# A change to a kernel

A Trainium2 kernel in Tile for eight cores. Each change is traced through the code before it is run; then its result is given, and at the end why.

## The inputs

From the reference program:

~~~python
kernel_name = 'mk_macaron_d1_jaxref_r8_b4aebe'
~~~

The reference program's inputs, by name, type and shape, before any split over the cores:

~~~text
L0_attn_x: bfloat16 [4, 1024, 128]
L0_attn_qkv_w: bfloat16 [384, 128]
L0_attn_qkv_b: bfloat16 [384]
L0_attn_out_w: bfloat16 [128, 128]
L0_attn_out_b: bfloat16 [128]
L0_ffn_ws1: bfloat16 [128, 128]
L0_ffn_bs1: bfloat16 [128]
L0_ffn_ws2: bfloat16 [128, 128]
L0_ffn_bs2: bfloat16 [128]
L0_ffn_We1: bfloat16 [31, 128, 128]
L0_ffn_Be1: bfloat16 [31, 128]
L0_ffn_We2: bfloat16 [31, 128, 128]
L0_ffn_Be2: bfloat16 [31, 128]
L0_ffn_Wr: bfloat16 [128, 31]
L0_ffn_br: bfloat16 [31]
~~~

## The kernel

This version passes the check below. Parts that the changes do not touch are left out, as marked.

~~~python
import ml_dtypes
import numpy as np
import concourse.bass as bass
from concourse import mybir
F32 = mybir.dt.float32
BF = mybir.dt.bfloat16
AF = mybir.ActivationFunctionType
ALU = mybir.AluOpType
AX = mybir.AxisListType
P = 128
NQ = 4
# ... lines 12 to 46 stand in the diff
            d.succ.append(o)
        o.ndep = len(o.deps)
# ... lines 49 to 70 stand in the diff
                if free[e] > t:
# ... lines 72 to 88 stand in the diff
                    if o.acq:
                        s = [x for x in slots[o.acq] if x is not None]
                        if not s:
                            continue
                        if min(s) > t:
                            nxt.append(min(s))
# ... lines 95 to 104 stand in the diff
                    i = min(
                        (i for i in range(len(L)) if L[i] is not None),
# ... lines 107 to 135 stand in the diff
    x = ins["L0_attn_x"]
    out = outs[0][:]
    cb_np, w_np = _consts()
    cb_d = nc.inline_tensor(cb_np)
    w_d = nc.inline_tensor(w_np)
    with (
        tc.sbuf_pool(name="const", bufs=1) as cp,
        tc.sbuf_pool(name="work", bufs=4) as wp,
        tc.tile_pool(name="dram", bufs=4, space=bass.MemoryType.DRAM) as drp,
        tc.psum_pool(name="ph", bufs=3) as php,
        tc.psum_pool(name="pacc", bufs=2) as pap,
        tc.psum_pool(name="pm", bufs=3) as pmp,
    ):
        S = Sched({"ph": 3, "acc": 2, "pm": 3})
        T = {}
# ... lines 151 to 184 stand in the diff
        E = cp.tile([P, NQ, 8, 9], F32, name="E")
        oE = cp.tile([P, NQ, 8, P], BF, name="oE")
        x1 = [cp.tile([P, P], F32, name=f"x1_{q}") for q in range(NQ)]
        x2 = [cp.tile([P, P], F32, name=f"x2_{q}") for q in range(NQ)]
        x3 = [cp.tile([P, P], BF, name=f"x3_{q}") for q in range(NQ)]
        def dma(dst, src, nbytes, run, deps=(), bias=0, q="SP"):
            rate = 0.344 if run >= 512 else 0.18
            if q == "SP":
                return S.add(
                    "SP", 370, lambda: nc.sync.dma_start(out=dst, in_=src), deps,
# ... lines 195 to 244 stand in the diff
            e0, e1 = 8 * g, min(8 * g + 8, 31)
            d_w2.append(
# ... lines 247 to 290 stand in the diff
                W2[:, 31, :], ws2r[:], 0.5, 1.0, ALU.mult, ALU.mult
            ),
            [d_ws2],
        )
        def center(dst, src, bias, n, deps, eng, prio=0):
            box = {}
            def mm():
# ... lines 298 to 321 stand in the diff
            T["pw"] = p = pm(BF)
# ... lines 323 to 342 stand in the diff
                "DVE", 70,
                lambda: nc.vector.tensor_scalar(ve[:], mv[:, 1:2], EPS, None, ALU.add),
                [a], bias=bias,
            )
            a = S.add(
                "POOL", 505,
                lambda: nc.gpsimd.tensor_tensor(rs[:], ve[:], mhalf[:], ALU.pow),
                [a, k_c], bias=bias,
            )
            k_xn = a = S.add(
                "DVE", 256,
                lambda: nc.vector.tensor_scalar(
                    xn[:], xin, mv[:, 0:1], rs[:], ALU.subtract, ALU.mult
                ),
# ... lines 357 to 476 stand in the diff
                        in_=T[key + "d"][c0:c1, :]
                        .unsqueeze(0)
                        .to_broadcast([P, c1 - c0, P]),
# ... lines 480 to 486 stand in the diff
            for g in range(8):
                def l1(g=g):
                    T[key, g] = ph = php.tile([P, 512], F32, name="ph")
                    for k in range(4):
                        nc.tensor.matmul(
# ... lines 492 to 498 stand in the diff
                        h[:].rearrange("p e t -> p (e t)"), T[key, g][:], AF.Gelu
# ... lines 500 to 514 stand in the diff
                k_h.append(a)
            prev = None
            for j, g in enumerate(L2ORDER):
                def l2(g=g, j=j):
                    if j == 0:
                        T[key + "a"] = acc = pap.tile([P, P], F32, name="acc")
                        nc.tensor.matmul(acc[:], gT[:], B2[:], start=True, stop=False)
                    acc = T[key + "a"]
                    h = T[key, "h", g]
                    for k in range(4):
                        nc.tensor.matmul(
                            acc[:], h[:, k, :], W2[:, 4 * g + k, :],
                            start=False, stop=(j == 7 and k == 3),
                        )
                deps = [k_h[g], prev, d_w2[g // 2]]
                if j == 0:
                    deps += [k_gT, d_B2, d_bs2]
# ... lines 532 to 539 stand in the diff
                lambda: nc.vector.tensor_tensor(
                    x_out, T[key + "a"][:], xr[:], ALU.add
                ),
                [prev, k_xr], rel="acc", bias=bias,
# ... lines 544 to 550 stand in the diff
                    xb[:], T[key][:, 0:P], C, None, ALU.add
                ),
                [k_tr], rel="pm", bias=bias,
            )
            qk = wp.tile([P, 2, P], BF, name="qk" + key, bufs=1)
            qx = wp.tile([P, 4, P], BF, name="qx" + key, bufs=1)
            kt = wp.tile([P, P], BF, name="kt" + key, bufs=1)
            va = vaug[q]
            def mv():
                T[key + "v"] = p = pm()
# ... lines 561 to 574 stand in the diff
                lambda: nc.vector.tensor_scalar(
                    kt[:], T[key + "v"][:, 0:P], 0.0, 1e-6, ALU.max, ALU.add
                ),
                [k_v, k_va], rel="pm", bias=bias,
            )
            def mqk():
                T[key + "k"] = p = pm()
                nc.tensor.matmul(p[:, 0:P], qkvc[:, 0:P], xb[:], start=True, stop=True)
                nc.tensor.matmul(
# ... lines 584 to 590 stand in the diff
                    qk[:].rearrange("p a t -> p (a t)"), T[key + "k"][:, 0:256],
                    0.0, 1e-6, ALU.max, ALU.add,
                ),
                [a], rel="pm", bias=bias,
            )
            k_qx = S.add(
                "POOL", 1107,
                lambda: nc.gpsimd.tensor_tensor(
                    qx[:], qk[:, 0:1, :].to_broadcast([P, 4, P]), qmask, ALU.mult
                ),
# ... lines 601 to 631 stand in the diff
                    E[:, q, :, :], sc[:], remote_sem=cc.sems[q],
                    repeat="R p f -> S p R f",
                )
                cc.wait_inc(cc.sems[q], 16, acquire=[E[:, q, :, :]])
            a = S.add("POOL", 60, send, [a], extra=1500, bias=bias)
            a = S.add(
                "DVE", 144,
                lambda: nc.vector.tensor_tensor(
                    pe[:], E[:, q, :, :].rearrange("p r e -> p e r"),
                    wsel[:].unsqueeze(1).to_broadcast([P, 9, 8]), ALU.mult,
                ),
                [a, d_ws], bias=bias,
            )
            a = S.add(
                "DVE", 144,
# ... lines 647 to 649 left out
            k_sp = S.add(
                "DVE", 219,
                lambda: nc.vector.tensor_tensor(
                    sp[:], bd9, pc[:].unsqueeze(1).to_broadcast([P, 16, 9]), ALU.mult
                ),
# ... lines 655 to 695 stand in the diff
            oT = wp.tile([P, P], BF, name="oT" + key, bufs=1)
            avv = lambda: T[key + "o"][:, 0:144].rearrange("p (h e) -> p h e", e=9)
            a = S.add(
                "DVE", 85,
# ... lines 700 to 704 left out
            a = S.add(
                "DVE", 150, lambda: nc.vector.reciprocal(rd[:], den[:]), [a], bias=bias
            )
            a = S.add(
                "DVE", 202,
                lambda: nc.vector.tensor_tensor(
                    o[:], avv()[:, :, 0:8], rd[:].to_broadcast([P, 16, 8]), ALU.mult
                ),
                [a], rel="pm", bias=bias,
            )
            def otr():
                T[key + "t"] = p = pm(BF)
# ... lines 717 to 723 stand in the diff
            )
            def proj():
# ... lines 726 to 732 stand in the diff
                [a], rel="pm", bias=bias,
            )
        def finish(q, dep, cc, bias):
            def send():
                cc.remote_dma_broadcast_einops(
                    oE[:, q, :, :], x3[q][:], remote_sem=cc.sems[NQ + q],
                    repeat="R p f -> S p R f",
                )
                cc.wait_inc(cc.sems[NQ + q], 16, acquire=[oE[:, q, :, :]])
            a = S.add("POOL", 60, send, [dep], extra=2000, bias=bias)
            S.add(
                "SP", 370,
# ... lines 745 to 747 left out
                [a], dma=1456, bias=bias,
            )
        with (
            tc.collective(
                replica_groups=[list(range(8))], shared_outs=[E[:], oE[:]], sems=2 * NQ
            ) as cc,
# ... lines 754 to 763 stand in the diff
~~~

## The check

Each version is built for the chip and then run in the instruction-level simulator with its race detector on. The run must end, and the outputs must be finite and agree with the reference within bounds. A version can fail by a data race, a semaphore race, a deadlock, NaN or inf, wrong values, a read of memory that it has not written, or a refusal by the build. The simulator fills memory that was never written with NaN and refuses most reads of bytes that still belong to an earlier tile. Tile gives a tile its slot at its first write; tiles of one tag take their slots in the order in which the code first writes them, while other ready work may be reordered; a deadlock over slots is found when the kernel is built. The race detector takes semaphore waits and drains, with what follows from them, as order. Queue order serves between TensorE's matmuls and transposes, except in the row-tile case below; on another engine it does not order a compute instruction's write after an earlier compute instruction's read, whatever the distance. It also counts as data races, when nothing orders them, two engines on one PSUM bank and 32-partition quadrant, reads included; two matmuls from different row tiles of one tiling mode into one bank and quadrant; and two Pool instructions in which different Q7 cores both read or both write the same 16 partitions, the cores being counted from each operand's start partition. A wait on an engine's compute instruction covers its earlier compute instructions. Most reads of SBUF or PSUM bytes last written under another tensor's name are refused, padding included.

## Change 1, to the kernel above

~~~diff
--- before.py
+++ after.py
@@ -12,35 +12,40 @@
 NE = 32
 C = 0.5
 EPS = 1e-5
-NEG = -1.0e30
 def input_shard_spec():
     return {"L0_attn_x": (None, ("core_a", "core_b", "hbm"), None)}
 def _consts():
     s = np.arange(P)
-    neg = np.where(s[:, None] > s[None, :], NEG, 0.0).astype(np.float32)
+    tri = (s[:, None] % 64 <= s[None, :64]).astype(np.float32)
     bd = (np.arange(P)[:, None] // 8 == np.arange(16)[None, :]).astype(np.float32)
     bd9 = np.repeat(bd[:, :, None], 9, axis=2).reshape(P, 144)
     qm = ((np.arange(P)[:, None] % 32) // 8 == np.arange(4)[None, :]).astype(np.float32)
     qm = np.repeat(qm[:, :, None], P, axis=2).reshape(P, 512)
-    cb = np.concatenate([np.tile(neg, (1, 4)), bd9, qm], axis=1)
+    cb = np.concatenate([bd9, np.tile(tri, (1, 8)), qm], axis=1)
     w = np.zeros((8, 8), np.float32)
     for core in range(8):
         w[core, :core] = 1.0
     return cb.astype(ml_dtypes.bfloat16), w
 class Op:
     __slots__ = (
-        "eng", "dur", "fn", "deps", "acq", "rel", "extra", "dma", "bias",
+        "eng", "dur", "fn", "deps", "acq", "rel", "extra", "dma", "bias", "mm",
         "cp", "succ", "end", "ndep", "idx", "start",
     )
 class Sched:
     LAT = {"PE": 200, "DVE": 150, "ACT": 165, "POOL": 80, "SP": 0}
+    SELF = {"PE": 0, "DVE": 127, "ACT": 120, "POOL": 120, "SP": 0}
+    TICK, PHASE, ENTRY = 3413, 1449, 3060
     def __init__(self, caps):
         self.ops = []
         self.caps = caps
-    def add(self, eng, dur, fn, deps=(), acq=None, rel=None, extra=0, dma=0, bias=0):
+    def add(
+        self, eng, dur, fn, deps=(), acq=None, rel=None, extra=0, dma=0, bias=0, mm=None
+    ):
         o = Op()
         o.eng, o.dur, o.fn, o.acq, o.rel = eng, dur, fn, acq, rel
-        o.extra, o.dma, o.bias = extra, dma, bias
+        o.extra, o.dma, o.bias, o.mm = extra, dma, bias, mm
+        if mm:
+            o.dur = int(sum(m[0] for m in mm) * 0.513)
         o.deps = [d for d in deps if d is not None]
         o.succ, o.end, o.idx, o.start = [], None, len(self.ops), None
         for d in o.deps:
@@ -49,22 +54,39 @@
         self.ops.append(o)
         return o
     def _lat(self, a, b):
-        if a.eng == b.eng:
-            return {"PE": 0, "DVE": 127, "ACT": 120, "POOL": 120, "SP": 0}[a.eng]
-        return self.LAT[a.eng]
+        return self.SELF[a.eng] if a.eng == b.eng else self.LAT[a.eng]
+    def _pe(self, o, t):
+        for n, k, m in o.mm:
+            if (k, m) != self.tile:
+                t += 108
+                self.tile = (k, m)
+            tick = int((t - self.PHASE) // self.TICK)
+            full = self.cols.get(tick - 1, 0) >= self.ENTRY
+            streak = full and self.cols.get(tick - 2, 0) >= self.ENTRY
+            t += max(25, n * (0.513 if streak else (0.437 if full else 0.8334)))
+            tick = int((t - self.PHASE) // self.TICK)
+            self.cols[tick] = self.cols.get(tick, 0) + n * k / 128
+        return t
     def run(self):
+        self.tile, self.cols = (128, 128), {}
         for o in reversed(self.ops):
             t = 0
             for s in o.succ:
                 t = max(t, s.cp + self._lat(o, s))
             o.cp = t + o.dur + o.extra + (o.dma + 1540 if o.dma else 0)
         free = {e: 0 for e in ("PE", "DVE", "ACT", "POOL", "SP")}
+        free["POOL"] = 1000
         dma_free = 0
+        lanes = []
         slots = {k: [0] * v for k, v in self.caps.items()}
-        left = list(self.ops)
+        cand = {e: [] for e in free}
+        nleft = len(self.ops)
+        for o in self.ops:
+            if not o.ndep:
+                cand[o.eng].append((o, 0))
         order = []
         t = 0
-        while left:
+        while nleft:
             started = False
             nxt = []
             for e in free:
@@ -72,17 +94,10 @@
                     nxt.append(free[e])
                     continue
                 best = None
-                for o in left:
-                    if o.eng != e:
-                        continue
-                    r = 0
-                    for d in o.deps:
-                        if d.end is None:
-                            r = None
-                            break
-                        r = max(r, d.end + self._lat(d, o))
-                    if r is None:
-                        continue
+                for c in cand[e]:
+                    o, r = c
+                    if e == "SP" and len(lanes) >= 8:
+                        r = max(r, lanes[-8])
                     if r > t:
                         nxt.append(r)
                         continue
@@ -95,10 +110,11 @@
                             continue
                     k = (o.cp + o.bias, -o.idx)
                     if best is None or k > best[0]:
-                        best = (k, o)
+                        best = (k, c)
                 if best is None:
                     continue
-                o = best[1]
+                o = best[1][0]
+                cand[e].remove(best[1])
                 o.start = t
                 if o.acq:
                     L = slots[o.acq]
@@ -107,29 +123,42 @@
                         key=lambda i: L[i],
                     )
                     L[i] = None
-                o.end = t + o.dur + o.extra
-                free[e] = t + o.dur
+                free[e] = int(self._pe(o, t)) if o.mm else t + o.dur
+                o.end = free[e] + o.extra
                 if o.dma:
-                    dma_free = max(dma_free, t + o.dur + 640) + o.dma
+                    dma_free = max(dma_free, free[e] + 640) + o.dma
                     o.end = dma_free + 900
+                    if e == "SP":
+                        lanes.append(o.end)
                 if o.rel:
                     L = slots[o.rel]
                     L[L.index(None)] = o.end + 150
-                left.remove(o)
+                for s in o.succ:
+                    s.ndep -= 1
+                    if not s.ndep:
+                        cand[s.eng].append(
+                            (s, max(d.end + self._lat(d, s) for d in s.deps))
+                        )
+                nleft -= 1
                 order.append(o)
                 nxt.append(free[e])
                 started = True
-            if left:
+            if nleft and not started:
                 nx = [n for n in nxt if n > t]
-                if not nx:
-                    assert started, "schedule deadlock"
-                    continue
+                assert nx, "schedule deadlock"
                 t = min(nx)
         self.order = order
         return max(o.end for o in order)
     def emit(self):
         for o in self.order:
             o.fn()
+STAG = 4000
+WPRIO = 10000
+SPB = 0
+GCH = ((0, 8), (8, 20), (20, 31))
+PREPDVE = (2, 4, 6)
+POOLG = {(s, q): (2, 5) for s in (1, 2) for q in range(NQ)}
+L2ORDER = [0, 1, 3, 2, 4, 6, 5, 7]
 def kernel(tc, ins, outs):
     nc = tc.nc
     ins = {k: v[:] for k, v in ins.items()}
@@ -151,34 +180,33 @@
         def pm(dt=F32):
             return pmp.tile([P, 512], dt, name="pm" if dt == F32 else "pmb", tag="pm")
         xs = cp.tile([P, NQ, P], BF, name="xs")
-        cb = cp.tile([P, 512 + 144 + 512], BF, name="cb")
+        cb = cp.tile([P, 144 + 512 + 512], BF, name="cb")
         wsel = cp.tile([P, 8], F32, name="wsel")
         W1r = cp.tile([P, NE, P], BF, name="W1r")
         W1 = cp.tile([P, NE, P], BF, name="W1")
         W2 = cp.tile([P, NE, P], BF, name="W2")
         ws2r = cp.tile([P, P], BF, name="ws2r")
-        B2 = cp.tile([NE, P], BF, name="B2")
-        brow = cp.tile([1, NE * P], BF, name="brow")
-        qkvb = cp.tile([1, 384], BF, name="qkvb")
-        outb = cp.tile([1, P], BF, name="outb")
+        B2 = cp.tile([P, P], BF, name="B2")
+        brow = cp.tile([P, NE * P], BF, name="brow")
+        qkvb = cp.tile([P, 384], BF, name="qkvb")
+        outb = cp.tile([P, P], BF, name="outb")
         wr_b = cp.tile([P, 31], BF, name="wr_b")
         wr_f = cp.tile([P, 31], F32, name="wr_f")
-        br_b = cp.tile([1, 31], BF, name="br_b")
+        br_b = cp.tile([P, 32], BF, name="br_b")
         qkvr = cp.tile([P, 3, P], BF, name="qkvr")
         outwr = cp.tile([P, P], BF, name="outwr")
         idf = cp.tile([P, P], F32, name="idf")
         idb = cp.tile([P, P], BF, name="idb")
         cen = cp.tile([P, P], BF, name="cen")
-        invr = cp.tile([1, P], BF, name="invr")
-        oner = cp.tile([1, P], BF, name="oner")
+        invr = cp.tile([P, P], BF, name="invr")
+        oner = cp.tile([P, P], BF, name="oner")
         mhalf = cp.tile([P, 1], F32, name="mhalf")
-        ones31 = cp.tile([P, 31], F32, name="ones31")
         dummy = cp.tile([P, 8], BF, name="dummy")
-        neg_b = cb[:, 0:512]
-        bd9 = cb[:, 512:656].rearrange("p (h e) -> p h e", e=9)
+        bd9 = cb[:, 0:144].rearrange("p (h e) -> p h e", e=9)
+        tri = cb[:, 144:656]
         qmask = cb[:, 656:1168].rearrange("p (i t) -> p i t", t=P)
         vaug = [cp.tile([P, 16, 9], BF, name=f"vaug{q}") for q in range(NQ)]
-        gates = [cp.tile([P, NE], BF, name=f"gates{q}") for q in range(NQ)]
+        gates = [cp.tile([P, P], BF, name=f"gates{q}") for q in range(NQ)]
         qkvT = cp.tile([P, 384], BF, name="qkvT")
         qkvc = cp.tile([P, 384], BF, name="qkvc")
         outT = cp.tile([P, P], BF, name="outT")
@@ -195,50 +223,85 @@
                     dma=max(40, int(nbytes / rate / 1000)), bias=bias,
                 )
             return S.add(
-                "POOL", 1000, lambda: nc.gpsimd.dma_start(out=dst, in_=src), deps,
+                "POOL", 530, lambda: nc.gpsimd.dma_start(out=dst, in_=src), deps,
                 dma=max(40, int(nbytes / rate / 1000)), bias=bias,
             )
         TOP = 10**6
+        def f32(ap):
+            return ap.bitcast(F32)
+        def warm0():
+            nc.vector.memset(oner[:], 1.0)
+        k_one = S.add("DVE", 140, warm0, bias=TOP + 9)
+        def warm():
+            p = pm()
+            for i in range(28):
+                nc.tensor.matmul(p[:, 0:P], oner[:], oner[:], start=True, stop=True)
+        k_warm = S.add(
+            "PE", 0, warm, [k_one], acq="pm", rel="pm", bias=TOP, mm=[(P, P, P)] * 28
+        )
         def consts0():
             nc.gpsimd.memset(idf[:], 0.0)
             nc.gpsimd.affine_select(
                 out=idf[:], in_=idf[:], pattern=[[-1, P]],
                 compare_op=ALU.not_equal, fill=1.0, base=0, channel_multiplier=1,
             )
-        k_id = S.add("POOL", 500, consts0, bias=TOP)
+        k_id = S.add("POOL", 600, consts0, bias=TOP)
+        def zero(eng, ap, dur, bias, e="DVE"):
+            return S.add(e, dur, lambda: eng.memset(ap, 0.0), bias=bias)
+        k_dm = zero(nc.vector, dummy[:], 60, TOP + 8)
+        k_z0 = zero(nc.vector, f32(brow[:, 0:2048]), 1075, TOP + 7)
+        k_z1 = zero(nc.gpsimd, f32(brow[:, 2048:4096]), 1100, TOP - 1, "POOL")
         def consts1():
-            nc.vector.memset(dummy[:], 0.0)
             nc.vector.memset(mhalf[:], -0.5)
-            nc.vector.memset(ones31[:], 1.0)
             nc.vector.memset(invr[:], 1.0 / (P * C))
-            nc.vector.memset(oner[:], 1.0)
-        k_c = S.add("DVE", 400, consts1, bias=TOP)
+            nc.vector.memset(f32(br_b[:]), 0.0)
+        k_c = S.add("DVE", 250, consts1, bias=TOP + 6)
+        def consts3():
+            for t in [B2] + gates:
+                nc.gpsimd.memset(f32(t[:]), 0.0)
+            for t in gates:
+                nc.gpsimd.memset(t[:, 31:32], 0.5)
+            nc.gpsimd.memset(f32(qkvb[:]), 0.0)
+            nc.gpsimd.memset(f32(outb[:]), 0.0)
+            for q in range(NQ):
+                nc.gpsimd.memset(vaug[q][:, :, 8:9], 1.0)
+        k_z2 = S.add("POOL", 1300, consts3, bias=TOP - 5)
         S.add(
             "ACT", 1400,
-            lambda: nc.scalar.activation(dummy[:], dummy[:], AF.Gelu), [k_c], bias=TOP,
+            lambda: nc.scalar.activation(dummy[:], dummy[:], AF.Gelu), [k_dm], bias=TOP,
         )
         def consts2():
             nc.vector.tensor_copy(idb[:], idf[:])
             nc.vector.tensor_scalar(cen[:], idf[:], -1.0 / P, None, ALU.add)
-        k_id2 = S.add("DVE", 300, consts2, [k_id], bias=TOP)
+        k_id2 = S.add("DVE", 350, consts2, [k_id], bias=TOP)
         we1 = ins["L0_ffn_We1"].rearrange("e d i -> d e i")
         we2 = ins["L0_ffn_We2"].rearrange("e i d -> i e d")
         n = TOP
         d_x = dma(xs[:], x.rearrange("b p d -> p b d"), 131072, 256, bias=n)
         d_w1 = [None] * 8
-        d_w1[0] = dma(W1r[:, 0:4, :], we1[:, 0:4, :], 131072, 256, bias=n - 1)
-        d_b1 = dma(
-            brow[:, 0 : 31 * P], ins["L0_ffn_Be1"].flatten().unsqueeze(0), 8000, 512,
-            bias=n - 2,
-        )
-        for g in range(1, 8):
-            e0, e1 = 4 * g, min(4 * g + 4, 31)
-            d_w1[g] = dma(
-                W1r[:, e0:e1, :], we1[:, e0:e1, :], 131072, 256, bias=n - 2 - g
-            )
+        def w1(g0, g1, prio):
+            e0, e1 = 4 * g0, min(4 * g1, 31)
+            d = dma(
+                W1r[:, e0:e1, :], we1[:, e0:e1, :], (e1 - e0) * 32768, 256, bias=prio
+            )
+            for g in range(g0, g1):
+                d_w1[g] = d
+        w1(0, 1, n - 1)
+        be1 = ins["L0_ffn_Be1"].flatten().unsqueeze(0)
+        d_wr = dma(wr_b[:], ins["L0_ffn_Wr"], 8000, 256, bias=n - 2)
+        d_b1a = dma(brow[0:1, 0:2048], be1[:, 0:2048], 4096, 512, [k_z0], bias=n - 3)
+        w1(1, 2, n - 4)
+        d_br = dma(br_b[0:1, 0:31], ins["L0_ffn_br"].unsqueeze(0), 62, 62, [k_c], bias=n - 5)
+        w1(2, 4, n - 6)
+        d_b1b = dma(
+            brow[0:1, 2048 : 31 * P], be1[:, 2048 : 31 * P], 4096, 512, [k_z1], bias=n - 7
+        )
+        w1(4, 6, n - 8)
+        w1(6, 8, n - 9)
         d_ws1 = dma(W1r[:, 31, :], ins["L0_ffn_ws1"], 32768, 256, bias=n - 10)
         d_bs1 = dma(
-            brow[:, 31 * P :], ins["L0_ffn_bs1"].unsqueeze(0), 256, 256, bias=n - 11
+            brow[0:1, 31 * P :], ins["L0_ffn_bs1"].unsqueeze(0), 256, 256, [k_z1],
+            bias=n - 11,
         )
         d_w2 = []
         for g in range(4):
@@ -247,44 +310,33 @@
                 dma(W2[:, e0:e1, :], we2[:, e0:e1, :], 262144, 256, bias=n - 12 - g)
             )
         d_ws2 = dma(ws2r[:], ins["L0_ffn_ws2"], 32768, 256, bias=n - 16)
-        d_wr = dma(wr_b[:], ins["L0_ffn_Wr"], 8000, 256, bias=n - 1, q="POOL")
-        d_br = dma(br_b[:], ins["L0_ffn_br"].unsqueeze(0), 62, 62, bias=n - 2, q="POOL")
-        lo = -10**5
-        d_B2 = dma(B2[0:31, :], ins["L0_ffn_Be2"], 8000, 256, bias=n - 3, q="POOL")
+        lo = 15000
+        d_B2 = dma(B2[0:31, :], ins["L0_ffn_Be2"], 8000, 256, [k_z2], bias=lo, q="POOL")
         d_bs2 = dma(
-            B2[31:32, :], ins["L0_ffn_bs2"].unsqueeze(0), 256, 256, bias=n - 4, q="POOL"
-        )
-        d_cb = dma(cb[:], cb_d[:], 300000, 2048, q="POOL", deps=[d_bs2], bias=lo)
+            B2[31:32, :], ins["L0_ffn_bs2"].unsqueeze(0), 256, 256, [k_z2], bias=lo,
+            q="POOL",
+        )
+        d_cb = dma(cb[:], cb_d[:], 300000, 2048, deps=[d_ws2], bias=lo)
         d_qw = dma(
             qkvr[:], ins["L0_attn_qkv_w"].rearrange("(j f) d -> f j d", f=P),
-            98304, 256, q="POOL", deps=[d_bs2], bias=lo,
+            98304, 256, deps=[d_ws2], bias=lo,
         )
         d_qb = dma(
-            qkvb[:], ins["L0_attn_qkv_b"].unsqueeze(0), 768, 512, q="POOL",
-            deps=[d_bs2], bias=lo,
-        )
-        d_ow = dma(
-            outwr[:], ins["L0_attn_out_w"], 32768, 256, q="POOL", deps=[d_bs2], bias=lo
-        )
+            qkvb[0:1, :], ins["L0_attn_qkv_b"].unsqueeze(0), 768, 512, q="POOL",
+            deps=[d_bs2], bias=lo - 10000,
+        )
+        d_ow = dma(outwr[:], ins["L0_attn_out_w"], 32768, 256, deps=[d_ws2], bias=lo)
         d_ob = dma(
-            outb[:], ins["L0_attn_out_b"].unsqueeze(0), 256, 256, q="POOL",
-            deps=[d_bs2], bias=lo,
+            outb[0:1, :], ins["L0_attn_out_b"].unsqueeze(0), 256, 256, q="POOL",
+            deps=[d_bs2], bias=lo - 10000,
         )
         def load_wsel():
             pid = nc.gpsimd.partition_id()
             nc.gpsimd.dma_start(
                 out=wsel[:], in_=w_d[bass.ds(pid, 1), :].to_broadcast([P, 8])
             )
-        d_ws = S.add("POOL", 2000, load_wsel, [d_bs2], dma=100, bias=lo)
-        def ones_cols():
-            for q in range(NQ):
-                nc.gpsimd.memset(gates[q][:, 31:32], 0.5)
-            for q in range(NQ):
-                nc.gpsimd.memset(vaug[q][:, :, 8:9], 1.0)
-        k_ones = S.add("POOL", 500, ones_cols, bias=n - 5)
-        k_wr = S.add(
-            "DVE", 100, lambda: nc.vector.tensor_copy(wr_f[:], wr_b[:]), [d_wr], bias=TOP
-        )
+        d_ws = S.add("POOL", 2300, load_wsel, [d_bs2], dma=60, bias=lo - 10000)
+        k_wr = S.add("DVE", 100, lambda: nc.vector.tensor_copy(wr_f[:], wr_b[:]), [d_wr])
         k_ws2 = S.add(
             "POOL", 250,
             lambda: nc.gpsimd.tensor_scalar(
@@ -298,24 +350,28 @@
                 box["p"] = p = pm()
                 nc.tensor.matmul(p[:, 0:n], cen[:], src, start=True, stop=False)
                 nc.tensor.matmul(p[:, 0:n], invr[:], bias, start=False, stop=True)
-            a = S.add("PE", int(n * 1.3), mm, deps + [k_id2, k_c], acq="pm", bias=prio)
+            a = S.add(
+                "PE", 0, mm, deps + [k_id2, k_c], acq="pm", bias=prio,
+                mm=[(n, P, P)] * 2,
+            )
             if eng == "ACT":
                 f = lambda: nc.scalar.copy(dst, box["p"][:, 0:n])
                 d = 52 + int(n / 1.2)
             else:
                 f = lambda: nc.vector.tensor_copy(dst, box["p"][:, 0:n])
-                d = 69 + int(n / 0.96)
+                d = 65 + int(n / 0.96)
             return S.add(eng, d, f, [a], rel="pm", bias=prio)
         w1f = W1[:].rearrange("p e i -> p (e i)")
         w1rf = W1r[:].rearrange("p e i -> p (e i)")
         k_w1 = []
         for g in range(8):
             sl = slice(g * 512, g * 512 + 512)
-            deps = [d_w1[g], d_b1] + ([d_ws1, d_bs1] if g == 7 else [])
+            deps = [d_w1[g], d_b1a if g < 4 else d_b1b]
+            deps += [d_ws1, d_bs1] if g == 7 else []
             k_w1.append(
                 center(
                     w1f[:, sl], w1rf[:, sl], brow[:, sl], 512, deps,
-                    "DVE" if g in (0, 2, 5, 7) else "ACT", prio=50000,
+                    "DVE" if g in PREPDVE else "ACT", prio=WPRIO,
                 )
             )
         def attn_w():
@@ -323,20 +379,21 @@
             for j in range(3):
                 nc.tensor.transpose(p[:, j * P : j * P + P], qkvr[:, j, :], idb[:])
             nc.tensor.transpose(p[:, 384:512], outwr[:], idb[:])
-        a = S.add("PE", 300, attn_w, [d_qw, d_ow, k_id2], acq="pm")
+        a = S.add(
+            "PE", 0, attn_w, [d_qw, d_ow, k_id2], acq="pm", mm=[(P, P, P)] * 4
+        )
         def attn_w2():
-            nc.vector.tensor_copy(qkvT[:], T["pw"][:, 0:384])
-            nc.vector.tensor_copy(outT[:], T["pw"][:, 384:512])
-        a = S.add("DVE", 500, attn_w2, [a], rel="pm")
+            nc.scalar.copy(qkvT[:], T["pw"][:, 0:384])
+            nc.scalar.copy(outT[:], T["pw"][:, 384:512])
+        a = S.add("ACT", 530, attn_w2, [a], rel="pm")
         k_outT = a
-        k_qkvc = center(qkvc[:], qkvT[:], qkvb[:], 384, [a, d_qb], "DVE")
-        def layernorm(key, xin, deps, bias, gp=True):
-            st = wp.tile([P, 6], F32, name=f"st{key}", bufs=1)
-            mv = wp.tile([P, 2], F32, name=f"mv{key}", bufs=1)
-            ve = wp.tile([P, 1], F32, name=f"ve{key}", bufs=1)
-            rs = wp.tile([P, 1], F32, name=f"rs{key}", bufs=1)
-            xn = wp.tile([P, P], F32, name=f"xn{key}", bufs=1)
-            xb = wp.tile([P, P], BF, name=f"xb{key}", bufs=1)
+        k_qkvc = center(qkvc[:], qkvT[:], qkvb[:], 384, [a, d_qb, k_z2], "DVE")
+        def layernorm(key, xin, deps, bias, dt):
+            st = wp.tile([P, 6], F32, name="st" + key, bufs=1)
+            mv = wp.tile([P, 2], F32, name="mv" + key, bufs=1)
+            ve = wp.tile([P, 1], F32, name="ve" + key, bufs=1)
+            rs = wp.tile([P, 1], F32, name="rs" + key, bufs=1)
+            xn = wp.tile([P, P], dt, name="xn" + key, bufs=1)
             a = S.add("DVE", 202, lambda: nc.vector.bn_stats(st[:], xin), deps, bias=bias)
             a = S.add("DVE", 75, lambda: nc.vector.bn_aggr(mv[:], st[:]), [a], bias=bias)
             a = S.add(
@@ -357,120 +414,121 @@
                 [a], bias=bias,
             )
             def tr():
-                T[key] = p = pm()
-                nc.tensor.transpose(p[:, 0:P], xn[:], idf[:])
-            k_tr = S.add("PE", 130, tr, [a, k_id], acq="pm", bias=bias)
-            return xn, xb, k_xn, k_tr
-        POOLG = (2, 5)
-        L2ORDER = [0, 1, 3, 2, 4, 6, 5, 7]
+                T[key] = p = pm(dt)
+                nc.tensor.transpose(p[:, 0:P], xn[:], (idf if dt == F32 else idb)[:])
+            k_tr = S.add(
+                "PE", 0, tr, [a, k_id, k_id2], acq="pm", bias=bias,
+                mm=[(512 if dt == F32 else P, P, P)],
+            )
+            return xn, k_xn, k_tr
         def ffn(st, q, xin, dep, x_out, bias):
             key = f"f{st}{q}"
-            xn, xb, k_xn, k_tr = layernorm(key, xin, dep, bias)
+            xn, k_xn, k_tr = layernorm(key, xin, dep, bias, F32)
+            xb = wp.tile([P, P], BF, name="xb" + key, bufs=1)
             xf = wp.tile([P, P], F32, name="xf" + key, bufs=1)
             hx = wp.tile([P, P], F32, name="hx" + key, bufs=1)
             xr = wp.tile([P, P], F32, name="xr" + key, bufs=1)
+            k_xf = S.add(
+                "ACT", 160, lambda: nc.scalar.copy(xf[:], T[key][:, 0:P]),
+                [k_tr], bias=bias,
+            )
             k_xb = S.add(
                 "DVE", 202,
                 lambda: nc.vector.tensor_scalar(
                     xb[:], T[key][:, 0:P], C, None, ALU.add
                 ),
-                [k_tr], bias=bias,
-            )
-            k_xf = S.add(
-                "ACT", 160, lambda: nc.scalar.copy(xf[:], T[key][:, 0:P]),
-                [k_tr, k_xb], rel="pm", bias=bias,
-            )
-            a = S.add(
-                "POOL", 200,
+                [k_tr, k_xf], rel="pm", bias=bias,
+            )
+            a = S.add(
+                "POOL", 260,
                 lambda: nc.gpsimd.tensor_scalar(
                     hx[:], xn[:], 0.5, 1.0, ALU.mult, ALU.mult
                 ),
                 [k_xn], bias=bias - 3000,
             )
             k_xr = S.add(
-                "POOL", 320,
+                "POOL", 381,
                 lambda: nc.gpsimd.tensor_tensor(xr[:], hx[:], xin, ALU.add),
                 [a], bias=bias - 3000,
             )
             def rt():
                 T[key + "r"] = p = pm()
                 nc.tensor.matmul(p[:, 0:31], xf[:], wr_f[:], start=True, stop=False)
-                nc.tensor.matmul(p[:, 0:31], oner[:], br_b[:], start=False, stop=True)
-            k_r = S.add("PE", 200, rt, [k_xf, k_wr, d_br, k_c], acq="pm", bias=bias)
+                nc.tensor.matmul(
+                    p[:, 0:31], oner[:], br_b[:, 0:31], start=False, stop=True
+                )
+            k_r = S.add(
+                "PE", 0, rt, [k_xf, k_wr, d_br, k_c], acq="pm", bias=bias,
+                mm=[(124, P, P), (31, P, P)],
+            )
             m8 = wp.tile([P, 8], F32, name="m8" + key, bufs=1)
-            y = wp.tile([P, 31], F32, name="y" + key, bufs=1)
+            hm = wp.tile([P, 1], F32, name="hm" + key, bufs=1)
             th = wp.tile([P, 31], F32, name="th" + key, bufs=1)
             u = wp.tile([P, 31], F32, name="u" + key, bufs=1)
             r = wp.tile([P, 31], F32, name="r" + key, bufs=1)
             ex = wp.tile([P, 31], F32, name="ex" + key, bufs=1)
             sm = wp.tile([P, 1], F32, name="sm" + key, bufs=1)
-            em = wp.tile([P, 31], F32, name="em" + key, bufs=1)
             rsm = wp.tile([P, 1], F32, name="rsm" + key, bufs=1)
-            gT = wp.tile([NE, P], BF, name="gT" + key, bufs=1)
+            mk = wp.tile([P, 31], F32, name="mk" + key, bufs=1)
+            gT = wp.tile([P, P], BF, name="gT" + key, bufs=1)
             gq = gates[q]
             L = lambda: T[key + "r"][:, 0:31]
             k_m8 = S.add("DVE", 101, lambda: nc.vector.max(m8[:], L()), [k_r], bias=bias)
-            a = S.add(
-                "DVE", 120,
+            k_hm = S.add(
+                "DVE", 69,
+                lambda: nc.vector.tensor_scalar(hm[:], m8[:, 0:1], 0.5, None, ALU.mult),
+                [k_m8], bias=bias,
+            )
+            k_th = S.add(
+                "ACT", 170,
+                lambda: nc.scalar.activation(th[:], L(), AF.Tanh, bias=hm[:], scale=-0.5),
+                [k_hm], bias=bias,
+            )
+            k_mk = S.add(
+                "DVE", 160,
                 lambda: nc.vector.tensor_scalar(
-                    y[:], L(), m8[:, 0:1], None, ALU.subtract
-                ),
-                [k_m8], bias=bias,
-            )
-            a = S.add(
-                "ACT", 119,
-                lambda: nc.scalar.activation(th[:], y[:], AF.Tanh, scale=0.5),
-                [a], bias=bias,
+                    mk[:], L(), m8[:, 2:3], 0.5, ALU.is_ge, ALU.mult
+                ),
+                [k_m8, k_th], rel="pm", bias=bias,
             )
             a = S.add(
                 "DVE", 85,
-                lambda: nc.vector.tensor_scalar(
-                    u[:], th[:], -1.0, 1.0, ALU.mult, ALU.add
-                ),
-                [a], bias=bias,
+                lambda: nc.vector.tensor_scalar(u[:], th[:], 1.0, None, ALU.add),
+                [k_th], bias=bias,
             )
             a = S.add("DVE", 169, lambda: nc.vector.reciprocal(r[:], u[:]), [a], bias=bias)
             a = S.add(
                 "DVE", 160,
                 lambda: nc.vector.scalar_tensor_tensor(
-                    ex[:], r[:], 2.0, ones31[:], ALU.mult, ALU.subtract, accum_out=sm[:]
-                ),
-                [a, k_c], bias=bias,
-            )
-            k_em = S.add(
-                "DVE", 130,
+                    ex[:], th[:], 1.0, r[:], ALU.subtract, ALU.mult, accum_out=sm[:]
+                ),
+                [a], bias=bias,
+            )
+            a = S.add("DVE", 75, lambda: nc.vector.reciprocal(rsm[:], sm[:]), [a], bias=bias)
+            a = S.add(
+                "DVE", 160,
                 lambda: nc.vector.scalar_tensor_tensor(
-                    em[:], L(), m8[:, 2:3], ex[:], ALU.is_ge, ALU.mult
-                ),
-                [a], rel="pm", bias=bias,
-            )
-            a = S.add(
-                "DVE", 140, lambda: nc.vector.reciprocal(rsm[:], sm[:]), [a], bias=bias
-            )
-            a = S.add(
-                "DVE", 120,
-                lambda: nc.vector.tensor_scalar(
-                    gq[:, 0:31], em[:], rsm[:], 0.5, ALU.mult, ALU.mult
-                ),
-                [a, k_em, k_ones], bias=bias,
+                    gq[:, 0:31], ex[:], rsm[:], mk[:], ALU.mult, ALU.mult
+                ),
+                [a, k_mk, k_z2], bias=bias,
             )
             def gtr():
                 T[key + "g"] = p = pm(BF)
-                nc.tensor.transpose(p[0:NE, 0:P], gq[:], idb[:])
-            a = S.add("PE", 66, gtr, [a], acq="pm", bias=bias)
+                nc.tensor.transpose(p[:, 0:P], gq[:], idb[:])
+            a = S.add("PE", 0, gtr, [a, k_id2], acq="pm", bias=bias, mm=[(P, P, P)])
             k_gT = S.add(
-                "DVE", 131,
-                lambda: nc.vector.tensor_copy(gT[:], T[key + "g"][0:NE, 0:P]),
+                "ACT", 160,
+                lambda: nc.scalar.copy(gT[:], T[key + "g"][:, 0:P]),
                 [a], rel="pm", bias=bias,
             )
             def gwr():
                 T[key + "d"] = gd = drp.tile([31, P], BF, name="gd")
                 nc.sync.dma_start(out=gd[:], in_=gT[0:31, :])
-            k_gd = S.add("SP", 370, gwr, [k_gT], dma=44, bias=bias)
+            k_gd = S.add("SP", 370, gwr, [k_gT], dma=44, bias=bias + SPB)
             k_gb = []
-            for ci, (c0, c1) in enumerate(((0, 8), (8, 20), (20, 31))):
+            for ci, (c0, c1) in enumerate(GCH):
                 def gbc(c0=c0, c1=c1, ci=ci):
-                    if ci == 0:
+                    if key + "gb" not in T:
                         T[key + "gb"] = wp.tile([P, 31, P], BF, name="gb")
                     nc.sync.dma_start(
                         out=T[key + "gb"][:, c0:c1, :],
@@ -480,7 +538,8 @@
                     )
                 k_gb.append(
                     S.add(
-                        "SP", 370, gbc, [k_gd] + k_gb, dma=(c1 - c0) * 95, bias=bias
+                        "SP", 370, gbc, [k_gd], dma=(c1 - c0) * 95,
+                        bias=bias + SPB - 10 * ci,
                     )
                 )
             k_h = []
@@ -492,7 +551,9 @@
                             ph[:, k * P : k * P + P], W1[:, 4 * g + k, :], xb[:],
                             start=True, stop=True, skip_group_check=True,
                         )
-                a = S.add("PE", 264, l1, [k_xb, k_w1[g]], acq="ph", bias=bias)
+                a = S.add(
+                    "PE", 0, l1, [k_xb, k_w1[g]], acq="ph", bias=bias, mm=[(P, P, P)] * 4
+                )
                 def gelu(g=g):
                     T[key, "h", g] = h = wp.tile([P, 4, P], BF, name=f"h{g}")
                     nc.scalar.activation(
@@ -500,15 +561,15 @@
                     )
                 a = S.add("ACT", 478, gelu, [a], rel="ph", bias=bias)
                 n = min(4, 31 - 4 * g)
-                gbd = k_gb[0 if g < 2 else (1 if g < 5 else 2)]
-                def gate(g=g, n=n):
+                gbd = next(k_gb[i] for i, c in enumerate(GCH) if c[1] >= 4 * g + n)
+                pool = g in POOLG[st, q]
+                def gate(g=g, n=n, pool=pool):
                     h = T[key, "h", g]
-                    eng = nc.gpsimd if g in POOLG else nc.vector
-                    eng.tensor_tensor(
+                    (nc.gpsimd if pool else nc.vector).tensor_tensor(
                         h[:, 0:n, :], h[:, 0:n, :],
                         T[key + "gb"][:, 4 * g : 4 * g + n, :], ALU.mult,
                     )
-                if g in POOLG:
+                if pool:
                     a = S.add("POOL", 1107, gate, [a, gbd], bias=bias)
                 else:
                     a = S.add("DVE", 335 if n == 4 else 269, gate, [a, gbd], bias=bias)
@@ -532,8 +593,8 @@
                 if g == 7:
                     deps.append(k_ws2)
                 prev = S.add(
-                    "PE", 264 + (66 if j == 0 else 0), l2, deps,
-                    acq="acc" if j == 0 else None, bias=bias,
+                    "PE", 0, l2, deps, acq="acc" if j == 0 else None, bias=bias,
+                    mm=[(P, P, P)] * (5 if j == 0 else 4),
                 )
             return S.add(
                 "DVE", 202,
@@ -544,7 +605,8 @@
             )
         def attn(q, xin, dep, x_out, cc, bias):
             key = f"a{q}"
-            xn, xb, k_xn, k_tr = layernorm(key, xin, dep, bias)
+            xn, k_xn, k_tr = layernorm(key, xin, dep, bias, BF)
+            xb = wp.tile([P, P], BF, name="xb" + key, bufs=1)
             k_xb = S.add(
                 "DVE", 202,
                 lambda: nc.vector.tensor_scalar(
@@ -561,14 +623,16 @@
                 nc.tensor.matmul(
                     p[:, 0:256], xb[:], qkvc[:, P:384], start=True, stop=True
                 )
-            k_v = S.add("PE", 132, mv, [k_xb, k_qkvc], acq="pm", bias=bias)
+            k_v = S.add(
+                "PE", 0, mv, [k_xb, k_qkvc], acq="pm", bias=bias, mm=[(256, P, P)]
+            )
             k_va = S.add(
                 "ACT", 160,
                 lambda: nc.scalar.copy(
                     va[:, :, 0:8],
                     T[key + "v"][:, P:256].rearrange("p (h e) -> p h e", e=8),
                 ),
-                [k_v, k_ones], bias=bias,
+                [k_v, k_z2], bias=bias,
             )
             k_kt = S.add(
                 "DVE", 202,
@@ -584,7 +648,9 @@
                     p[:, P : 2 * P], qkvc[:, P : 2 * P], xb[:], start=True, stop=True,
                     skip_group_check=True,
                 )
-            a = S.add("PE", 132, mqk, [k_xb, k_qkvc], acq="pm", bias=bias)
+            a = S.add(
+                "PE", 0, mqk, [k_xb, k_qkvc], acq="pm", bias=bias, mm=[(P, P, P)] * 2
+            )
             k_qk = S.add(
                 "DVE", 335,
                 lambda: nc.vector.tensor_scalar(
@@ -601,31 +667,42 @@
                 [k_qk, d_cb], bias=bias,
             )
             sms = wp.tile([P, 16, 9], F32, name="sms" + key, bufs=1)
+            sa = wp.tile([P, 16, 9], BF, name="sa" + key, bufs=1)
             sc = wp.tile([P, 9], F32, name="sc" + key, bufs=1)
             pe = wp.tile([P, 9, 8], F32, name="pe" + key, bufs=1)
             pc = wp.tile([P, 9], F32, name="pc" + key, bufs=1)
             sp = wp.tile([P, 16, 9], BF, name="sp" + key, bufs=1)
             def mst():
                 T[key + "s"] = p = pm()
+                vf = va[:].rearrange("p h e -> p (h e)")
+                nc.tensor.matmul(p[:, 0:144], kt[:], vf, start=True, stop=True)
                 nc.tensor.matmul(
-                    p[:, 0:144], kt[:], va[:].rearrange("p h e -> p (h e)"),
-                    start=True, stop=True,
-                )
-            a = S.add("PE", 80, mst, [k_kt, k_va], acq="pm", bias=bias)
-            a = S.add(
+                    p[:, 256:400], kt[0:64, :], vf[0:64, :], start=True, stop=True,
+                    skip_group_check=True,
+                )
+            k_st = S.add(
+                "PE", 0, mst, [k_kt, k_va], acq="pm", bias=bias,
+                mm=[(144, P, P), (144, 64, P)],
+            )
+            blocks = lambda c: T[key + "s"][:, c : c + 144].rearrange(
+                "p (h e) -> p h e", e=9
+            )
+            k_sms = S.add(
                 "DVE", 219,
-                lambda: nc.vector.tensor_tensor(
-                    sms[:], T[key + "s"][:, 0:144].rearrange("p (h e) -> p h e", e=9),
-                    bd9, ALU.mult,
-                ),
-                [a, d_cb], rel="pm", bias=bias,
+                lambda: nc.vector.tensor_tensor(sms[:], blocks(0), bd9, ALU.mult),
+                [k_st, d_cb], bias=bias,
+            )
+            k_sa = S.add(
+                "DVE", 219,
+                lambda: nc.vector.tensor_tensor(sa[:], blocks(256), bd9, ALU.mult),
+                [k_st, d_cb, k_sms], rel="pm", bias=bias,
             )
             a = S.add(
                 "DVE", 219,
                 lambda: nc.vector.tensor_reduce(
                     sc[:], sms[:].rearrange("p h e -> p e h"), AX.X, ALU.add
                 ),
-                [a], bias=bias,
+                [k_sms], bias=bias,
             )
             def send():
                 cc.remote_dma_broadcast_einops(
@@ -655,41 +732,52 @@
                 [a], bias=bias,
             )
             SS, k_S = [], []
-            for j in range(4):
-                sj = wp.tile([P, 4, P], BF, name=f"S{j}" + key, bufs=1)
+            for b in range(2):
+                sj = wp.tile([P, 8, 64], BF, name=f"S{b}" + key, bufs=1)
                 SS.append(sj)
-                def msc(j=j):
-                    T[key, "S", j] = ps = pm()
-                    nc.tensor.matmul(ps[:], idb[:], neg_b, start=True, stop=False)
-                    nc.tensor.matmul(
-                        ps[:], qk[32 * j : 32 * j + 32, 1, :],
-                        qx[32 * j : 32 * j + 32, :, :].rearrange("p i t -> p (i t)"),
-                        start=False, stop=True,
-                    )
-                a = S.add("PE", 526, msc, [k_qk, k_qx, d_cb, k_id2], acq="pm", bias=bias)
-                k_S.append(
-                    S.add(
-                        "ACT", 478,
-                        lambda j=j, sj=sj: nc.scalar.activation(
-                            sj[:].rearrange("p i t -> p (i t)"), T[key, "S", j][:],
-                            AF.Relu,
-                        ),
-                        [a], rel="pm", bias=bias,
-                    )
-                )
+                def msc(b=b):
+                    T[key, "S", b] = ps = pm()
+                    for jj in range(2):
+                        j = 2 * b + jj
+                        for h in range(2):
+                            nc.tensor.matmul(
+                                ps[64 * h : 64 * h + 64, jj * 256 : jj * 256 + 256],
+                                qk[32 * j : 32 * j + 32, 1, 64 * h : 64 * h + 64],
+                                qx[32 * j : 32 * j + 32, :, 64 * h : 64 * h + 64],
+                                start=True, stop=True, skip_group_check=True,
+                            )
+                a = S.add(
+                    "PE", 0, msc, [k_qk, k_qx], acq="pm", bias=bias,
+                    mm=[(256, 32, 64)] * 2,
+                )
+                f = lambda b=b, sj=sj: nc.vector.tensor_tensor(
+                    sj[:].rearrange("p i t -> p (i t)"), T[key, "S", b][:], tri, ALU.mult
+                )
+                k_S.append(S.add("DVE", 602, f, [a, d_cb], rel="pm", bias=bias))
             def mav():
                 T[key + "o"] = av = pm()
                 for hd in range(16):
+                    for h in range(2):
+                        hs = slice(64 * h, 64 * h + 64)
+                        nc.tensor.matmul(
+                            av[hs, hd * 9 : hd * 9 + 9], SS[hd // 8][hs, hd % 8, :],
+                            va[hs, hd, :], start=(hd == 0), stop=False,
+                            skip_group_check=True,
+                        )
+                f = lambda t: t[:].rearrange("p h e -> p (h e)")
+                nc.tensor.matmul(
+                    av[64:128, 0:144], qk[:, 0, 64:128], f(sa),
+                    start=False, stop=False, skip_group_check=True,
+                )
+                for h in range(2):
                     nc.tensor.matmul(
-                        av[:, hd * 9 : hd * 9 + 9], SS[hd // 4][:, hd % 4, :],
-                        va[:, hd, :], start=(hd == 0), stop=False,
-                        skip_group_check=True,
+                        av[64 * h : 64 * h + 64, 0:144], qk[:, 0, 64 * h : 64 * h + 64],
+                        f(sp), start=False, stop=True, skip_group_check=True,
                     )
-                nc.tensor.matmul(
-                    av[:, 0:144], qk[:, 0, :], sp[:].rearrange("p h e -> p (h e)"),
-                    start=False, stop=True, skip_group_check=True,
-                )
-            a = S.add("PE", 520, mav, k_S + [k_sp, k_va, k_qk], acq="pm", bias=bias)
+            a = S.add(
+                "PE", 0, mav, k_S + [k_sp, k_sa, k_va, k_qk], acq="pm", bias=bias,
+                mm=[(9, 64, 64)] * 32 + [(144, P, 64)] * 3,
+            )
             den = wp.tile([P, 16, 1], F32, name="den" + key, bufs=1)
             rd = wp.tile([P, 16, 1], F32, name="rd" + key, bufs=1)
             o = wp.tile([P, 16, 8], BF, name="o" + key, bufs=1)
@@ -717,7 +805,7 @@
                 nc.tensor.transpose(
                     p[:, 0:P], o[:].rearrange("p h e -> p (h e)"), idb[:]
                 )
-            a = S.add("PE", 66, otr, [a], acq="pm", bias=bias)
+            a = S.add("PE", 0, otr, [a], acq="pm", bias=bias, mm=[(P, P, P)])
             a = S.add(
                 "ACT", 160, lambda: nc.scalar.copy(oT[:], T[key + "t"][:, 0:P]), [a],
                 rel="pm", bias=bias,
@@ -726,7 +814,10 @@
                 T[key + "p"] = p = pm()
                 nc.tensor.matmul(p[:, 0:P], oner[:], outb[:], start=True, stop=False)
                 nc.tensor.matmul(p[:, 0:P], oT[:], outT[:], start=False, stop=True)
-            a = S.add("PE", 132, proj, [a, k_outT, d_ob, k_c], acq="pm", bias=bias)
+            a = S.add(
+                "PE", 0, proj, [a, k_outT, d_ob, k_one], acq="pm", bias=bias,
+                mm=[(P, P, P)] * 2,
+            )
             return S.add(
                 "DVE", 202,
                 lambda: nc.vector.tensor_tensor(x_out, T[key + "p"][:, 0:P], xin, ALU.add),
@@ -754,10 +845,10 @@
             tc.manual_schedule(),
         ):
             for q in range(NQ):
-                b = -4000 * q
+                b = -STAG * q
                 k = ffn(1, q, xs[:, q, :], [d_x], x1[q][:], b)
                 k = attn(q, x1[q][:], [k], x2[q][:], cc, b)
                 k = ffn(2, q, x2[q][:], [k], x3[q][:], b)
                 finish(q, k, cc, b)
-            print("planned", S.run())
+            S.run()
             S.emit()
~~~

### Trace

1. The diff, in order.
 - Constants: `neg` becomes `tri`; `cb` becomes bd9 0:144, tri 144:656, qmask 656:1168.
 - `Op` and `Sched`: `mm` costs, `_pe`, candidate lists, SP `lanes`. They alter emission order only.
 - Tiles: `B2`, `brow`, `qkvb`, `outb`, `br_b`, `invr`, `oner`, `gates`, `gT` grow to 128 partitions.
 - Start: `warm0`, 28 warm matmuls in one pm slot, zero memsets, `consts3`.
 - Loads: regrouped `w1`, split Be1, more DMAs on SP.
 - `center`, `attn_w`: costs, and copies on ACT.
 - `layernorm`: dtype argument; attention transposes in bf16.
 - Router: `hm`, `mk`, new softmax algebra, full-width gate transpose.
 - `gbc`: no chaining between chunks.
 - Attention: `mst` gains a 64-row matmul, `sa` appears, four score tiles become two, the mask moves to DVE, `mav` becomes halved.
 - End: `S.run()` without a print.

2. Do the new scheduler's orders respect dependencies? An op enters `cand` only when `s.ndep` reaches 0, and that is decremented only when a predecessor is appended to `order`. Emission is topological. For `warm`, acq and rel are on one op: one of the three pm entries becomes None, then `L[L.index(None)]` fills it again. Slots of pm are released in the model only after the op marked `rel`, so a fourth pm write never precedes the reader that frees a slot.

3. Are the widened bias rows fully written? `brow` is 4096 bf16 columns. `k_z0` zeroes 0:2048 as 1024 fp32 words, `k_z1` zeroes 2048:4096; `d_b1a` depends on `k_z0`, `d_b1b` and `d_bs1` on `k_z1`. Row 0 receives 0:2048, 2048:3968 and 3968:4096. Groups 0, 3 and 7 read 0:512, 1536:2048 and 3584:4096, with the matching DMA as dependency. `invr` is constant on all 128 rows, the other 127 rows of `brow` are zero, so the product is the same. `br_b` is zeroed in `consts1`, before `d_br`. `qkvb` and `outb` are zeroed in `consts3`; their DMAs follow `d_bs2`, which follows `k_z2`. Every byte has a writer.

4. `B2` and `gates`: `consts3` zeroes them, then sets gate column 31 to 0.5. Columns 32:128 stay zero, so `gT` rows 32:128 are zero against zero `B2` rows. DMAs fill `B2` rows 0:31 and 31:32 after `k_z2`. The Pool memsets begin at partition 0, so each Q7 core meets its own 16 partitions in every one.

5. Is the new softmax right? With y = max − L, `th` = tanh(y/2), and (th − 1)/(th + 1) = −exp(−y). `sm` is the negative sum and `rsm` its reciprocal, so `ex * rsm` is positive; `mk` is 0.5 or 0 by the third-largest test. For large y, th is 1, u is 2 and ex is 0. No division by zero arises, since y is at least 0 and u at least 1. `hm` is a [P,1] fp32 bias, legal on ScalarE. `k_mk` releases the slot after `k_th`, and the max read precedes both.

6. `gbc` unchained: whichever chunk is emitted first creates the tile, because of `if key + "gb" not in T`. The chunks 0:8, 8:20, 20:31 are disjoint. For g=0 the needed end is 4, chunk 0; g=4 needs 20, chunk 1; g=7 needs 31, chunk 2. A fifth `gb` belongs to the second ffn, whose inputs depend on its own quarter's first ffn having finished, so a slot is free in dependency order.

7. Attention's bf16 transpose: `pm(dt)` gives a bf16 PSUM tile, `xn` is bf16 and `idb` is bf16, so dtypes match. `idb` comes from `k_id2`, which is a dependency.

8. `mst`: first `p[:, 0:144]` with K=128, then `p[:, 256:400]` with `kt[0:64, :]`. Both use start=True in one bank; the second clears bits, not data, and its columns are disjoint. One row tile only in the 64-row mode. `k_sa` waits for `k_sms`, so DVE reads both before release.

9. The score matmuls. Before, each j had its own tile, `T[key, "S", j] = ps = pm()`. Now `T[key, "S", b] = ps = pm()` once, then for jj in 0, 1 with `j = 2 * b + jj`, and h in 0, 1:
 `ps[64 * h : 64 * h + 64, jj * 256 : jj * 256 + 256]`, `qk[32 * j : 32 * j + 32, 1, ...]`.
 The tile is [P, 512] fp32, 2048 bytes, exactly one bank. For b=0:
 - jj=0, h=0: input partitions 0:32, row tile 0; output partitions 0:64, columns 0:256.
 - jj=0, h=1: row tile 0; output 64:128, columns 0:256.
 - jj=1, h=0: input partitions 32:64, row tile 32; output 0:64, columns 256:512.
 - jj=1, h=1: row tile 32; output 64:128, columns 256:512.
 For b=1 the row tiles are 64 and 96. All four instructions have K=32 and M=64, hence one tiling mode.

10. Does anything separate the first and third? They write quadrants 0 and 1 of the same bank from row tiles 0 and 32. The columns are disjoint, but the Trainium skill's PSUM page states that collisions go by bank and quadrant, not by address, and that different row tiles may not access the same bank at the same time, which software must prevent. TensorE's program order is what stands between them; the check excludes queue order across row tiles. Tile gives two TensorE instructions queue order only. The matmul in between, jj=0 h=1, carries no wait on the first. The op's dependencies `[k_qk, k_qx]` gate the whole group from outside, and the reader on DVE comes after all four. No order stands between them. The same pair occurs for h=1 in quadrants 2 and 3, for b=1, and for every q.

11. The mask: s%64 ≤ t for the two 64-halves, with queries 64:128 receiving first-half keys through `sa`. The causal sum is complete, and `sp` adds earlier cores. Values are sound if the writes land.

12. `mav`: h=0 uses rows 0:64 into `av[0:64]`, h=1 rows 64:128 into `av[64:128]`. Different row tiles, but different quadrants, so this pair is clear. The closing three matmuls have K=128, another mode. `start=(hd == 0)` clears each half's own quadrants once; later columns find clear bits and overwrite, and `sa` and `sp` accumulate.

13. Weighing: the router, memset, loading and halved output changes close. The riskiest access, two row tiles sharing the score tile's bank and quadrants, does not close, and it occurs on every schedule. Nothing earlier in the build or run is seen to refuse. The forecast is a PSUM bank conflict between the jj=0 and jj=1 score matmuls, reported as a data race.

Verdict before the run: it fails with a data race (chance of passing: 5 in 100).

### Result

The version failed with a data race.

~~~text
concourse.bass_interp.WorkerRaceCondition: Worker process crashed during simulation: 1 (exit code 1), 2 (exit code 1), 3 (exit code 1), 4 (exit code 1), 5 (exit code 1), 6 (exit code 1), 7 (exit code 1), 8 (exit code 1)
Worker 1 raised bass_rust.PsumBankConflict: PSUM bank conflict (core 0): PE WRITE(pm_988) and the earlier PE WRITE(pm_988) both use PSUM bank 7, partitions 0-31, and nothing orders them: the earlier instruction is PE instruction #528 and engine PE is only synchronized with PE instructions through #462. PSUM collision: two Tensor Engine matmuls from different row tiles (stationary operands at SBUF partitions 0 and 32, tiling mode 32x64) write the same PSUM bank quadrant (partitions 0-63 and 0-63) without ordering. The PE array runs different row tiles of one tiling mode concurrently; on trn2 th [cut]
Prior Instruction I-989 :  PE Matmult wait:S[Pool_88]>=39 out=[dt.float32@pm_988_set:[[512, 64], [1, 256]]] in=[dt.bfloat16@qxa0_192_set:[[512, 32], [128, 4], [1, 64]], dt.bfloat16@qka0_191_set+128:[[256, 32], [1, 64]]] start_tensor_calc=True stop_tensor_calc=True tile_size=(32, 64) tile_position=(0, 0) ldweights=False  layer=timed_kernel
Current Instruction I-991 :  PE Matmult out=[dt.float32@pm_988_set+256:[[512, 64], [1, 256]]] in=[dt.bfloat16@qxa0_192_set+16384:[[512, 32], [128, 4], [1, 64]], dt.bfloat16@qka0_191_set+8320:[[256, 32], [1, 64]]] start_tensor_calc=True stop_tensor_calc=True tile_size=(32, 64) tile_position=(32, 0) ldweights=False  layer=timed_kernel
Prior Instruction Traceback:
File "kernel.py", line 854, in kernel
S.emit()
File "kernel.py", line 154, in emit
o.fn()
File "kernel.py", line 743, in msc
nc.tensor.matmul(
~~~

## Trying a fix

Step 10 found this fault. The message's `pm_988` is one score tile `ps` of quarter 0, bank 7: I-989 is jj=0, h=0 at tile position (0, 0), I-991 is jj=1, h=0 at (32, 0), and both write partitions 0-63. The patch gives each row tile of the scores its own PSUM tile.

~~~diff
--- before.py
+++ after.py
@@ -736,23 +736,23 @@
                 sj = wp.tile([P, 8, 64], BF, name=f"S{b}" + key, bufs=1)
                 SS.append(sj)
-                def msc(b=b):
-                    T[key, "S", b] = ps = pm()
-                    for jj in range(2):
-                        j = 2 * b + jj
+                for jj in range(2):
+                    def msc(j=2 * b + jj):
+                        T[key, "S", j] = ps = pm()
                         for h in range(2):
                             nc.tensor.matmul(
-                                ps[64 * h : 64 * h + 64, jj * 256 : jj * 256 + 256],
+                                ps[64 * h : 64 * h + 64, 0:256],
                                 qk[32 * j : 32 * j + 32, 1, 64 * h : 64 * h + 64],
                                 qx[32 * j : 32 * j + 32, :, 64 * h : 64 * h + 64],
                                 start=True, stop=True, skip_group_check=True,
                             )
-                a = S.add(
-                    "PE", 0, msc, [k_qk, k_qx], acq="pm", bias=bias,
-                    mm=[(256, 32, 64)] * 2,
-                )
-                f = lambda b=b, sj=sj: nc.vector.tensor_tensor(
-                    sj[:].rearrange("p i t -> p (i t)"), T[key, "S", b][:], tri, ALU.mult
-                )
-                k_S.append(S.add("DVE", 602, f, [a, d_cb], rel="pm", bias=bias))
+                    a = S.add(
+                        "PE", 0, msc, [k_qk, k_qx], acq="pm", bias=bias,
+                        mm=[(256, 32, 64)],
+                    )
+                    f = lambda j=2 * b + jj, jj=jj, sj=sj: nc.vector.tensor_tensor(
+                        sj[:].rearrange("p i t -> p (i t)")[:, jj * 256 : jj * 256 + 256],
+                        T[key, "S", j][:, 0:256], tri[:, 0:256], ALU.mult,
+                    )
+                    k_S.append(S.add("DVE", 335, f, [a, d_cb], rel="pm", bias=bias))
             def mav():
                 T[key + "o"] = av = pm()
~~~

Each score tile now holds one row tile, whose two halves use different quadrants; a reused bank is written only after the DVE mask has read it. `pm` still has 3 slots and SBUF use is unchanged. The mask reads the 256 written columns, and `tri` repeats every 64, so its first 256 serve both halves. The risks are a changed emission order and a later fault that the early stop hid, for instance in `mav`, whose row tiles share a bank in different quadrants. Chance of passing: 80 in 100.

The patched version passed the check.

The pass confirms that one `pm()` tile per row tile removes the conflict, at every `b` and `q`; the patched version was not run on a chip. The patch cures the fault and keeps the 64-wide halves, `sa` and the mask on DVE. It gives up the packing: four half-filled score tiles and four mask instructions per quarter, where the change had two of each. The feared later fault in `mav` did not appear.

## Why change 1 failed

The deciding rule is on the Trainium skill's PSUM page: matmuls from different row tiles of one tiling mode may not write one bank and quadrant unordered, and neither disjoint columns nor queue order excuses it.

Before the change each `j` had its own score tile. It held one 32-row tile's matmul, after a mask matmul over all 128 rows, which is another tiling mode.

The fault is one of the chip as well: that page records error 1004 at four or more columns per matmul, and these write 256.

The trace in hindsight. Step 10 decided it, on the bank, row tiles and output partitions that step 9 worked out by hand. The pairs at h=1, at b=1 and at other q follow by the same arithmetic but are not in the printed message. Step 12's finding that the two row tiles of `av` are clear is borne out for the checker: the patched version keeps those writes, in different quadrants, and passes. One slip has no bearing on the result: step 1 lists `gates` among the tiles that grow to 128 partitions, but it was `[P, NE]` before and gains only columns.

To carry over. When small-K matmuls are packed into one PSUM tile, list for each the start partition of its inputs and its output's bank and quadrants; two different row tiles of one tiling mode meeting in one bank and quadrant with no wait or explicit drain to order them conflict even at disjoint columns.
